# A change to a kernel

A Trainium2 kernel in Tile. Each change is traced through the code before it is run; then its result is given, and at the end why.

## The inputs

From the reference program:

~~~python
kernel_name = 'mk_pixart_seq_d1_seqx_r2_67aa4b'
~~~

The reference program's inputs, by name, type and shape:

~~~text
x: float32 [16, 1024, 512]
ctx_1024: float32 [16, 64, 512]
cond_1024: float32 [16, 512]
L0_xcond_Wq: float32 [512, 512]
L0_xcond_bq: float32 [512]
L0_xcond_Wkv: float32 [512, 1024]
L0_xcond_bkv: float32 [1024]
L0_xcond_Wp: float32 [512, 512]
L0_xcond_bp: float32 [512]
L0_xcond_Wss_q: float32 [512, 1024]
L0_xcond_bss_q: float32 [1024]
L0_xcond_Wss_kv: float32 [512, 1024]
L0_xcond_bss_kv: float32 [1024]
~~~

## The kernel

This version passes the check below.

~~~python
import math
from contextlib import ExitStack
import concourse.bass as bass
import concourse.tile as tile
from concourse import mybir
from concourse._compat import with_exitstack
from concourse.masks import make_identity
F32 = mybir.dt.float32
AF = mybir.ActivationFunctionType
ALU = mybir.AluOpType
AX = mybir.AxisListType
PSUM = bass.MemoryType.PSUM
P = 128
EPS = 1e-5
@with_exitstack
def cross_attention_block(
    ctx: ExitStack,
    tc: tile.TileContext,
    x: bass.AP,
    context: bass.AP,
    cond: bass.AP,
    w_q: bass.AP,
    b_q: bass.AP,
    w_kv: bass.AP,
    b_kv: bass.AP,
    w_p: bass.AP,
    b_p: bass.AP,
    w_ss_q: bass.AP,
    b_ss_q: bass.AP,
    w_ss_kv: bass.AP,
    b_ss_kv: bass.AP,
    out: bass.AP,
):
    nc = tc.nc
    B, LQ, H = x.shape
    LKV = context.shape[1]
    NH = 16
    DH = H // NH
    NC = H // P
    HPC = P // DH
    NPAIR = NH // 2
    TB = 512
    NT = TB // P
    BPB = LQ // TB
    NB = B * BPB
    TPB = LQ // P
    NSLOT = 3
    SCALE = 1.0 / math.sqrt(DH)
    assert H == 512 and 2 * LKV == P and BPB == 2 and NC == 4 and 2 * B * NC <= TB
    const = ctx.enter_context(tc.tile_pool(name="const", bufs=1))
    xpool = ctx.enter_context(tc.tile_pool(name="xpool", bufs=4))
    hpool = ctx.enter_context(tc.tile_pool(name="hpool", bufs=2))
    qpool = ctx.enter_context(tc.tile_pool(name="qpool", bufs=1))
    ppool = ctx.enter_context(tc.tile_pool(name="ppool", bufs=2 * NT))
    apool = ctx.enter_context(tc.tile_pool(name="apool", bufs=3))
    opool = ctx.enter_context(tc.tile_pool(name="opool", bufs=1))
    obpool = ctx.enter_context(tc.tile_pool(name="obpool", bufs=3))
    kvpool = ctx.enter_context(tc.tile_pool(name="kvpool", bufs=1))
    small = ctx.enter_context(tc.tile_pool(name="small", bufs=4))
    ps_s = ctx.enter_context(tc.tile_pool(name="ps_s", bufs=2, space=PSUM))
    ps_m = ctx.enter_context(tc.tile_pool(name="ps_m", bufs=4, space=PSUM))
    def bank(name):
        return ps_m.tile([P, TB], F32, tag="mm", name=name)
    c_sb = const.tile([B, H], F32, name="c_sb")
    nc.sync.dma_start(c_sb, cond)
    NBR = 6 * NC
    brow = const.tile([NBR, P], F32, name="brow")
    at = 0
    for src, n in ((b_ss_q, 2 * NC), (b_ss_kv, 2 * NC), (b_q, NC), (b_kv[0:H], NC)):
        nc.sync.dma_start(brow[at : at + n, :], src.rearrange("(r f) -> r f", f=P))
        at += n
    ctx_tiles, x_tiles = {}, {}
    def load(b):
        if b % 2 == 0:
            t = kvpool.tile([P, H], F32, tag="ctx", name=f"ctx_{b}", bufs=2)
            nc.sync.dma_start(t, context[b : b + 2].rearrange("b k h -> (b k) h"))
            ctx_tiles[b] = t
        for s in range(BPB):
            t = xpool.tile([P, NT, H], F32, tag="x", name=f"x_{b}_{s}")
            nc.sync.dma_start(
                t, x[b, s * TB : (s + 1) * TB, :].rearrange("(t p) h -> p t h", p=P)
            )
            x_tiles[b * BPB + s] = t
    PIECE = 2 * H // 4
    w_ss = {}
    for name, w, eng in (("kv", w_ss_kv, nc.scalar), ("q", w_ss_q, nc.gpsimd)):
        for j in range(4):
            t = ppool.tile([P, NC, PIECE], F32, tag="p", name=f"wss_{name}_{j}")
            eng.dma_start(
                t, w[:, j * PIECE : (j + 1) * PIECE].rearrange("(c p) o -> p c o", p=P)
            )
            w_ss[name, j] = t
    load(0)
    w_kv_sb = const.tile([P, NC, 2 * H], F32, name="w_kv_sb")
    nc.scalar.dma_start(w_kv_sb, w_kv.rearrange("(c p) o -> p c o", p=P))
    w_q_sb = const.tile([P, NC, H], F32, name="w_q_sb")
    nc.gpsimd.dma_start(w_q_sb, w_q.rearrange("(c p) o -> p c o", p=P))
    b_v_sb = const.tile([P, NPAIR, DH], F32, name="b_v_sb")
    b_v = b_kv[H : 2 * H].rearrange("(r two d) -> two r d", two=2, d=DH)
    for j in range(2):
        nc.gpsimd.dma_start(
            b_v_sb[j * LKV : (j + 1) * LKV], b_v[j : j + 1].to_broadcast([LKV, NPAIR, DH])
        )
    b_p_sb = const.tile([P, H], F32, name="b_p_sb")
    nc.gpsimd.dma_start(b_p_sb, b_p.rearrange("(o h) -> o h", o=1).to_broadcast([P, H]))
    w_p_sb = const.tile([P, NC, H], F32, name="w_p_sb")
    nc.gpsimd.dma_start(w_p_sb, w_p.rearrange("(c p) o -> p c o", p=P))
    ident = const.tile([P, P], F32, name="ident")
    make_identity(nc, ident)
    eps_sb = const.tile([P, 1], F32, name="eps_sb")
    nc.vector.memset(eps_sb, EPS)
    k_blk, v_blk = [], []
    for s in range(NSLOT):
        kt = const.tile([P, NC, HPC, LKV], F32, name=f"k_blk{s}")
        nc.vector.memset(kt, 0.0)
        k_blk.append(kt)
        vt = const.tile([P, NPAIR, 2 * DH], F32, name=f"v_blk{s}")
        nc.vector.memset(vt, 0.0)
        v_blk.append(vt)
    pb = bank("pb")
    nc.tensor.transpose(pb[:, :NBR], brow, ident[:NBR, :NBR])
    bias_t = const.tile([P, NBR], F32, name="bias_t")
    nc.vector.tensor_copy(bias_t, pb[:, :NBR])
    bq_t = bias_t[:, 4 * NC : 5 * NC]
    bk_t = bias_t[:, 5 * NC : 6 * NC]
    silu = const.tile([B, H], F32, name="silu")
    nc.scalar.activation(silu, c_sb, AF.Exp, scale=-1.0)
    nc.vector.tensor_scalar_add(silu, silu, 1.0)
    nc.vector.reciprocal(silu, silu)
    nc.vector.tensor_mul(silu, silu, c_sb)
    pc = bank("pc")
    for c in range(NC):
        nc.tensor.transpose(
            pc[:, c * B : (c + 1) * B], silu[:, c * P : (c + 1) * P], ident[:B, :B]
        )
    silu_t = const.tile([P, NC, B], F32, name="silu_t")
    nc.vector.tensor_copy(silu_t.rearrange("p c b -> p (c b)"), pc[:, : NC * B])
    ss = {}
    for name, off in (("kv", 2 * NC), ("q", 0)):
        pss = bank(f"pss_{name}")
        for o in range(2 * NC):
            j, r = divmod(o * P, PIECE)
            for c in range(NC):
                nc.tensor.matmul(
                    pss[:, o * B : (o + 1) * B],
                    lhsT=w_ss[name, j][:, c, r : r + P],
                    rhs=silu_t[:, c, :],
                    start=(c == 0),
                    stop=(c == NC - 1),
                )
        t = const.tile([P, 2 * NC, B], F32, name=f"ss_{name}")
        nc.vector.tensor_tensor(
            t,
            pss[:, : 2 * NC * B].rearrange("p (o b) -> p o b", b=B),
            bias_t[:, off : off + 2 * NC].unsqueeze(2).to_broadcast([P, 2 * NC, B]),
            ALU.add,
        )
        nc.vector.tensor_scalar_add(t[:, :NC, :], t[:, :NC, :], 1.0)
        ss[name] = t
    stats = {}
    def stats_of(b):
        rows = [x_tiles[b * BPB + t // NT][:, t % NT, :] for t in range(TPB)]
        if b % 2 == 0:
            rows.append(ctx_tiles[b])
        n = len(rows)
        mv = small.tile([P, TPB + 1, 2], F32, tag="mv", name=f"mv_{b}")
        for j, r in enumerate(rows):
            bs = small.tile([P, 6], F32, tag="bs", name=f"bs_{b}_{j}")
            nc.vector.bn_stats(bs, r)
            nc.vector.bn_aggr(mv[:, j, :], bs)
        rstd = small.tile([P, TPB + 1], F32, tag="rstd", name=f"rstd_{b}")
        nc.scalar.activation(rstd[:, :n], mv[:, :n, 1], AF.Sqrt, bias=eps_sb)
        nc.vector.reciprocal(rstd[:, :n], rstd[:, :n])
        stats[b] = (mv, rstd)
    def normalise(dst, src, b, j):
        mv, rstd = stats[b]
        nc.vector.tensor_scalar(
            dst, src, mv[:, j, 0:1], rstd[:, j : j + 1], ALU.subtract, ALU.mult
        )
    h_tiles = {}
    def hidden(i):
        b, s = divmod(i, BPB)
        h = hpool.tile([P, NT, H], F32, tag="h", name=f"h_{i}")
        for t in range(NT):
            normalise(h[:, t, :], x_tiles[i][:, t, :], b, s * NT + t)
            nc.gpsimd.tensor_add(x_tiles[i][:, t, :], x_tiles[i][:, t, :], b_p_sb)
        h_tiles[i] = h
    def keys_values(b):
        hk = kvpool.tile([P, H], F32, tag="hk", name=f"hk_{b}")
        normalise(hk, ctx_tiles.pop(b), b, TPB)
        pt = bank(f"pkt_{b}")
        for c in range(NC):
            nc.tensor.transpose(pt[:, c * P : (c + 1) * P], hk[:, c * P : (c + 1) * P], ident)
        xk = kvpool.tile([P, NC, 2, LKV], F32, tag="xk", name=f"xk_{b}")
        ptv = pt.rearrange("p (c j k) -> p c j k", c=NC, j=2)
        sk = ss["kv"]
        for c in range(NC):
            for j in range(2):
                nc.vector.tensor_scalar(
                    xk[:, c, j, :],
                    ptv[:, c, j, :],
                    sk[:, c, b + j : b + j + 1],
                    sk[:, NC + c, b + j : b + j + 1],
                    ALU.mult,
                    ALU.add,
                )
        pk = bank(f"pk_{b}")
        for o in range(NC):
            for c in range(NC):
                nc.tensor.matmul(
                    pk[:, o * P : (o + 1) * P],
                    lhsT=w_kv_sb[:, c, o * P : (o + 1) * P],
                    rhs=xk[:, c, :, :].rearrange("p j k -> p (j k)"),
                    start=(c == 0),
                    stop=(c == NC - 1),
                )
        pkv = pk.rearrange("p (c j k) -> p c j k", c=NC, j=2)
        for j in range(2):
            kt = k_blk[(b + j) % NSLOT]
            for n in range(HPC):
                rows = slice(n * DH, (n + 1) * DH)
                nc.vector.tensor_tensor(
                    kt[rows, :, n, :],
                    pkv[rows, :, j, :],
                    bk_t[rows].unsqueeze(2).to_broadcast([DH, NC, LKV]),
                    ALU.add,
                )
        wv = w_kv_sb[:, :, H : 2 * H].rearrange("p c (r two d) -> p c two r d", two=2, d=DH)
        for j in range(2):
            pv = bank(f"pv_{b}_{j}")
            vt = v_blk[(b + j) % NSLOT]
            for n in range(2):
                rows = slice(n * LKV, (n + 1) * LKV)
                for c in range(NC):
                    nc.tensor.matmul(
                        pv[rows, : NPAIR * DH],
                        lhsT=xk[:, c, j, :],
                        rhs=wv[:, c, n],
                        start=(c == 0),
                        stop=(c == NC - 1),
                    )
            for n in range(2):
                rows = slice(n * LKV, (n + 1) * LKV)
                nc.vector.tensor_tensor(
                    vt[rows, :, n * DH : (n + 1) * DH],
                    pv[rows, : NPAIR * DH].rearrange("p (r d) -> p r d", d=DH),
                    b_v_sb[rows],
                    ALU.add,
                )
    def queries(i):
        b = i // BPB
        h = h_tiles.pop(i)
        sq = ss["q"]
        xt = qpool.tile([P, NC, TB], F32, tag="xt", name=f"xt_{i}")
        for c in range(NC):
            pt = bank(f"pxt_{i}_{c}")
            for t in range(NT):
                nc.tensor.transpose(
                    pt[:, t * P : (t + 1) * P], h[:, t, c * P : (c + 1) * P], ident
                )
            nc.scalar.activation(
                xt[:, c, :],
                pt,
                AF.Identity,
                bias=sq[:, NC + c, b : b + 1],
                scale=sq[:, c, b : b + 1],
            )
        qt = qpool.tile([P, NC, TB], F32, tag="qt", name=f"qt_{i}")
        for o in range(NC):
            pq = bank(f"pq_{i}_{o}")
            for c in range(NC):
                nc.tensor.matmul(
                    pq,
                    lhsT=w_q_sb[:, c, o * P : (o + 1) * P],
                    rhs=xt[:, c, :],
                    start=(c == 0),
                    stop=(c == NC - 1),
                )
            nc.scalar.activation(qt[:, o, :], pq, AF.Identity, bias=bq_t[:, o : o + 1])
        return qt
    def weights(i, t, qt):
        kt = k_blk[(i // BPB) % NSLOT]
        psc = ps_s.tile([P, NH, LKV], F32, tag="sc", name=f"psc_{i}_{t}")
        for c in range(NC):
            nc.tensor.matmul(
                psc[:, c * HPC : (c + 1) * HPC, :].rearrange("p n k -> p (n k)"),
                lhsT=qt[:, c, t * P : (t + 1) * P],
                rhs=kt[:, c, :, :].rearrange("p n k -> p (n k)"),
                start=True,
                stop=True,
            )
        p = ppool.tile([P, NH, LKV], F32, tag="p", name=f"p_{i}_{t}")
        m = small.tile([P, NH], F32, tag="m", name=f"m_{i}_{t}")
        nc.vector.tensor_reduce(m, psc, AX.X, ALU.max)
        nc.vector.tensor_tensor(
            p, psc, m.unsqueeze(2).to_broadcast([P, NH, LKV]), ALU.subtract
        )
        nc.scalar.activation(p, p, AF.Exp, scale=SCALE)
        r = small.tile([P, NH], F32, tag="r", name=f"r_{i}_{t}")
        nc.vector.tensor_reduce(r, p, AX.X, ALU.add)
        nc.vector.reciprocal(r, r)
        nc.gpsimd.tensor_tensor(p, p, r.unsqueeze(2).to_broadcast([P, NH, LKV]), ALU.mult)
        return p
    def output_steps(i, ps):
        b, s = divmod(i, BPB)
        vt = v_blk[b % NSLOT]
        ot = opool.tile([P, NC, TB], F32, tag="ot", name=f"ot_{i}")
        at = {}
        def turn(c):
            a = apool.tile([P, 2, TB], F32, tag="at", name=f"at_{i}_{c}")
            for n in range(2):
                r = 2 * c + n
                pt = bank(f"pat_{i}_{r}")
                for t in range(NT):
                    nc.tensor.transpose(
                        pt[:, t * P : (t + 1) * P],
                        ps[t][:, 2 * r : 2 * r + 2, :].rearrange("p n k -> p (n k)"),
                        ident,
                    )
                nc.scalar.copy(a[:, n, :], pt)
            at[c] = a
        def mix(c):
            po = bank(f"po_{i}_{c}")
            a = at.pop(c)
            for n in range(2):
                nc.tensor.matmul(
                    po[n * 2 * DH : (n + 1) * 2 * DH, :],
                    lhsT=vt[:, 2 * c + n, :],
                    rhs=a[:, n, :],
                    start=True,
                    stop=True,
                )
            nc.vector.tensor_copy(ot[:, c, :], po)
        def project(t):
            pp = bank(f"pp_{i}_{t}")
            for c in range(NC):
                nc.tensor.matmul(
                    pp,
                    lhsT=ot[:, c, t * P : (t + 1) * P],
                    rhs=w_p_sb[:, c, :],
                    start=(c == 0),
                    stop=(c == NC - 1),
                )
            ob = obpool.tile([P, H], F32, tag="ob", name=f"ob_{i}_{t}")
            nc.vector.tensor_add(ob, pp, x_tiles[i][:, t, :])
            at_row = s * TB + t * P
            nc.sync.dma_start(out[b, at_row : at_row + P, :], ob)
        return [
            lambda: (turn(0), turn(1)),
            lambda: (mix(0), turn(2)),
            lambda: (mix(1), turn(3)),
            lambda: (mix(2), mix(3), *[project(t) for t in range(NT)]),
        ]
    stats_of(0)
    keys_values(0)
    hidden(0)
    load(1)
    steps = []
    for i in range(NB + 1):
        if i + 1 < NB:
            if (i + 1) % BPB == 0:
                stats_of((i + 1) // BPB)
            hidden(i + 1)
        if i < NB:
            qt = queries(i)
        ps = []
        for t in range(NT):
            if i < NB:
                ps.append(weights(i, t, qt))
            if steps:
                steps[t]()
        if i < NB:
            steps = output_steps(i, ps)
        x_tiles.pop(i - 1, None)
        nxt = (i + 1) // BPB
        if (i + 1) % BPB == 0 and nxt % 2 == 0 and nxt < B:
            keys_values(nxt)
        if i % BPB == 0 and i > 0 and i // BPB + 1 < B:
            load(i // BPB + 1)
_INS = [
    "x",
    "ctx_1024",
    "cond_1024",
    "L0_xcond_Wq",
    "L0_xcond_bq",
    "L0_xcond_Wkv",
    "L0_xcond_bkv",
    "L0_xcond_Wp",
    "L0_xcond_bp",
    "L0_xcond_Wss_q",
    "L0_xcond_bss_q",
    "L0_xcond_Wss_kv",
    "L0_xcond_bss_kv",
]
_OUTS = [((16, 1024, 512), "float32")]
def kernel(**inputs):
    import numpy as _np
    import concourse.bacc as _bacc
    import concourse.tile as _tile
    from concourse import mybir as _mybir
    from concourse.bass_utils import run_bass_kernel_spmd as _run
    nc = _bacc.Bacc("TRN2", target_bir_lowering=False, num_devices=1)
    arrays, args = {}, []
    for name in _INS:
        a = _np.ascontiguousarray(inputs[name])
        arrays[f"in_{name}_dram"] = a
        args.append(nc.dram_tensor(f"in_{name}_dram", a.shape, _mybir.dt.from_np(a.dtype), kind="ExternalInput").ap())
    for i, (shape, dtype) in enumerate(_OUTS):
        dt = _mybir.dt.from_np(_np.dtype(dtype))
        args.append(nc.dram_tensor(f"out_{i}_dram", shape, dt, kind="ExternalOutput").ap())
    with _tile.TileContext(nc) as tc:
        cross_attention_block(tc, *args)
    r = _run(nc, [arrays], core_ids=[0])
    return r.results[0]["out_0_dram"]
~~~

## The check

Each version is built for the chip and then run in the instruction-level simulator with its race detector on. The run must end, and the outputs must be finite and agree with the reference within bounds. A version can fail by a data race, a semaphore race, a deadlock, NaN or inf, wrong values, a read of memory that it has not written, or a refusal by the build. The simulator fills memory that was never written with NaN and refuses most reads of bytes that still belong to an earlier tile. Tile gives a tile its slot at its first write; tiles of one tag take their slots in the order in which the code first writes them, while other ready work may be reordered; a deadlock over slots is found when the kernel is built.

## Change 1, to the kernel above

~~~diff
--- before.py
+++ after.py
@@ -38,27 +38,26 @@
     DH = H // NH
     NC = H // P
     HPC = P // DH
-    NPAIR = NH // 2
     TB = 512
     NT = TB // P
     BPB = LQ // TB
     NB = B * BPB
-    TPB = LQ // P
-    NSLOT = 3
+    NJ = TB // 32
     SCALE = 1.0 / math.sqrt(DH)
-    assert H == 512 and 2 * LKV == P and BPB == 2 and NC == 4 and 2 * B * NC <= TB
+    assert H == 512 and 2 * LKV == P and BPB == 2 and NC == 4 and HPC == 4 and B == 16
     const = ctx.enter_context(tc.tile_pool(name="const", bufs=1))
-    xpool = ctx.enter_context(tc.tile_pool(name="xpool", bufs=4))
+    xpool = ctx.enter_context(tc.tile_pool(name="xpool", bufs=6))
     hpool = ctx.enter_context(tc.tile_pool(name="hpool", bufs=2))
     qpool = ctx.enter_context(tc.tile_pool(name="qpool", bufs=1))
-    ppool = ctx.enter_context(tc.tile_pool(name="ppool", bufs=2 * NT))
-    apool = ctx.enter_context(tc.tile_pool(name="apool", bufs=3))
-    opool = ctx.enter_context(tc.tile_pool(name="opool", bufs=1))
+    big = ctx.enter_context(tc.tile_pool(name="big", bufs=4))
+    rpool = ctx.enter_context(tc.tile_pool(name="rpool", bufs=2))
+    opool = ctx.enter_context(tc.tile_pool(name="opool", bufs=3))
     obpool = ctx.enter_context(tc.tile_pool(name="obpool", bufs=3))
     kvpool = ctx.enter_context(tc.tile_pool(name="kvpool", bufs=1))
-    small = ctx.enter_context(tc.tile_pool(name="small", bufs=4))
+    small = ctx.enter_context(tc.tile_pool(name="small", bufs=3))
     ps_s = ctx.enter_context(tc.tile_pool(name="ps_s", bufs=2, space=PSUM))
     ps_m = ctx.enter_context(tc.tile_pool(name="ps_m", bufs=4, space=PSUM))
+    ctx.enter_context(tc.manual_schedule())
     def bank(name):
         return ps_m.tile([P, TB], F32, tag="mm", name=name)
     c_sb = const.tile([B, H], F32, name="c_sb")
@@ -70,53 +69,45 @@
         nc.sync.dma_start(brow[at : at + n, :], src.rearrange("(r f) -> r f", f=P))
         at += n
     ctx_tiles, x_tiles = {}, {}
-    def load(b):
-        if b % 2 == 0:
-            t = kvpool.tile([P, H], F32, tag="ctx", name=f"ctx_{b}", bufs=2)
-            nc.sync.dma_start(t, context[b : b + 2].rearrange("b k h -> (b k) h"))
-            ctx_tiles[b] = t
-        for s in range(BPB):
-            t = xpool.tile([P, NT, H], F32, tag="x", name=f"x_{b}_{s}")
-            nc.sync.dma_start(
-                t, x[b, s * TB : (s + 1) * TB, :].rearrange("(t p) h -> p t h", p=P)
-            )
-            x_tiles[b * BPB + s] = t
-    PIECE = 2 * H // 4
+    def load_context(b):
+        t = kvpool.tile([P, H], F32, tag="ctx", name=f"ctx_{b}", bufs=2)
+        nc.sync.dma_start(t, context[b : b + 2].rearrange("b k h -> (b k) h"))
+        ctx_tiles[b] = t
+    def load_x(i):
+        b, s = divmod(i, BPB)
+        t = xpool.tile([P, NT, H], F32, tag="x", name=f"x_{i}")
+        nc.sync.dma_start(t, x[b, s * TB : (s + 1) * TB, :].rearrange("(t p) h -> p t h", p=P))
+        x_tiles[i] = t
+    load_context(0)
     w_ss = {}
-    for name, w, eng in (("kv", w_ss_kv, nc.scalar), ("q", w_ss_q, nc.gpsimd)):
-        for j in range(4):
-            t = ppool.tile([P, NC, PIECE], F32, tag="p", name=f"wss_{name}_{j}")
-            eng.dma_start(
-                t, w[:, j * PIECE : (j + 1) * PIECE].rearrange("(c p) o -> p c o", p=P)
-            )
+    for name, w, eng in (("kv", w_ss_kv, nc.scalar), ("q", w_ss_q, nc.sync)):
+        for j in range(2):
+            t = big.tile([P, NC, H], F32, tag="big", name=f"wss_{name}_{j}")
+            eng.dma_start(t, w[:, j * H : (j + 1) * H].rearrange("(c p) o -> p c o", p=P))
             w_ss[name, j] = t
-    load(0)
+    load_x(0)
     w_kv_sb = const.tile([P, NC, 2 * H], F32, name="w_kv_sb")
     nc.scalar.dma_start(w_kv_sb, w_kv.rearrange("(c p) o -> p c o", p=P))
     w_q_sb = const.tile([P, NC, H], F32, name="w_q_sb")
-    nc.gpsimd.dma_start(w_q_sb, w_q.rearrange("(c p) o -> p c o", p=P))
-    b_v_sb = const.tile([P, NPAIR, DH], F32, name="b_v_sb")
-    b_v = b_kv[H : 2 * H].rearrange("(r two d) -> two r d", two=2, d=DH)
-    for j in range(2):
-        nc.gpsimd.dma_start(
-            b_v_sb[j * LKV : (j + 1) * LKV], b_v[j : j + 1].to_broadcast([LKV, NPAIR, DH])
-        )
+    nc.sync.dma_start(w_q_sb, w_q.rearrange("(c p) o -> p c o", p=P))
+    load_x(1)
+    b_v_sb = const.tile([P, H], F32, name="b_v_sb")
+    nc.scalar.dma_start(b_v_sb, b_kv[H : 2 * H].rearrange("(o h) -> o h", o=1).to_broadcast([P, H]))
     b_p_sb = const.tile([P, H], F32, name="b_p_sb")
-    nc.gpsimd.dma_start(b_p_sb, b_p.rearrange("(o h) -> o h", o=1).to_broadcast([P, H]))
+    nc.scalar.dma_start(b_p_sb, b_p.rearrange("(o h) -> o h", o=1).to_broadcast([P, H]))
     w_p_sb = const.tile([P, NC, H], F32, name="w_p_sb")
-    nc.gpsimd.dma_start(w_p_sb, w_p.rearrange("(c p) o -> p c o", p=P))
+    nc.scalar.dma_start(w_p_sb, w_p.rearrange("(c p) o -> p c o", p=P))
+    for i in range(2, 5):
+        load_x(i)
     ident = const.tile([P, P], F32, name="ident")
     make_identity(nc, ident)
     eps_sb = const.tile([P, 1], F32, name="eps_sb")
     nc.vector.memset(eps_sb, EPS)
-    k_blk, v_blk = [], []
-    for s in range(NSLOT):
-        kt = const.tile([P, NC, HPC, LKV], F32, name=f"k_blk{s}")
-        nc.vector.memset(kt, 0.0)
-        k_blk.append(kt)
-        vt = const.tile([P, NPAIR, 2 * DH], F32, name=f"v_blk{s}")
-        nc.vector.memset(vt, 0.0)
-        v_blk.append(vt)
+    fold = const.tile([P, 2, 32], F32, name="fold")
+    nc.vector.memset(fold, 0.0)
+    for g in range(4):
+        rows = slice(32 * g, 32 * g + 32)
+        nc.vector.tensor_copy(fold[rows, g // 2, :], ident[rows, rows])
     pb = bank("pb")
     nc.tensor.transpose(pb[:, :NBR], brow, ident[:NBR, :NBR])
     bias_t = const.tile([P, NBR], F32, name="bias_t")
@@ -136,118 +127,139 @@
     silu_t = const.tile([P, NC, B], F32, name="silu_t")
     nc.vector.tensor_copy(silu_t.rearrange("p c b -> p (c b)"), pc[:, : NC * B])
     ss = {}
-    for name, off in (("kv", 2 * NC), ("q", 0)):
+    def scale_shift(name, off):
+        W = 2 * P
         pss = bank(f"pss_{name}")
-        for o in range(2 * NC):
-            j, r = divmod(o * P, PIECE)
-            for c in range(NC):
+        for c in range(NC):
+            for p in range(4):
                 nc.tensor.matmul(
-                    pss[:, o * B : (o + 1) * B],
-                    lhsT=w_ss[name, j][:, c, r : r + P],
-                    rhs=silu_t[:, c, :],
+                    pss[32 * p : 32 * p + B, :W],
+                    lhsT=silu_t[:, c, :],
+                    rhs=w_ss[name, p // 2][:, c, (p % 2) * W : (p % 2 + 1) * W],
                     start=(c == 0),
                     stop=(c == NC - 1),
                 )
+        rows = const.tile([P, W], F32, name=f"ssr_{name}")
+        nc.vector.memset(rows, 0.0)
+        for p in range(4):
+            nc.vector.tensor_copy(rows[32 * p : 32 * p + B, :], pss[32 * p : 32 * p + B, :W])
+        pst = bank(f"pst_{name}")
+        for s in range(2):
+            nc.tensor.transpose(pst[:, s * P : (s + 1) * P], rows[:, s * P : (s + 1) * P], ident)
         t = const.tile([P, 2 * NC, B], F32, name=f"ss_{name}")
         nc.vector.tensor_tensor(
-            t,
-            pss[:, : 2 * NC * B].rearrange("p (o b) -> p o b", b=B),
-            bias_t[:, off : off + 2 * NC].unsqueeze(2).to_broadcast([P, 2 * NC, B]),
+            t.rearrange("f (p s) b -> f s p b", s=2),
+            pst[:, : 2 * P].rearrange("f (s p b) -> f s p b", s=2, p=4)[:, :, :, :B],
+            bias_t[:, off : off + 2 * NC]
+            .rearrange("f (p s) -> f s p", s=2)
+            .unsqueeze(3)
+            .to_broadcast([P, 2, 4, B]),
             ALU.add,
         )
         nc.vector.tensor_scalar_add(t[:, :NC, :], t[:, :NC, :], 1.0)
         ss[name] = t
-    stats = {}
-    def stats_of(b):
-        rows = [x_tiles[b * BPB + t // NT][:, t % NT, :] for t in range(TPB)]
-        if b % 2 == 0:
-            rows.append(ctx_tiles[b])
-        n = len(rows)
-        mv = small.tile([P, TPB + 1, 2], F32, tag="mv", name=f"mv_{b}")
+    def stats_rows(rows, mv, at):
         for j, r in enumerate(rows):
-            bs = small.tile([P, 6], F32, tag="bs", name=f"bs_{b}_{j}")
+            bs = small.tile([P, 6], F32, tag="bs", name="bs")
             nc.vector.bn_stats(bs, r)
-            nc.vector.bn_aggr(mv[:, j, :], bs)
-        rstd = small.tile([P, TPB + 1], F32, tag="rstd", name=f"rstd_{b}")
-        nc.scalar.activation(rstd[:, :n], mv[:, :n, 1], AF.Sqrt, bias=eps_sb)
-        nc.vector.reciprocal(rstd[:, :n], rstd[:, :n])
-        stats[b] = (mv, rstd)
-    def normalise(dst, src, b, j):
-        mv, rstd = stats[b]
-        nc.vector.tensor_scalar(
-            dst, src, mv[:, j, 0:1], rstd[:, j : j + 1], ALU.subtract, ALU.mult
+            nc.vector.bn_aggr(mv[:, at + j, :], bs)
+    def rstd_of(mv, n, tag):
+        rstd = small.tile([P, 2, n], F32, tag=f"rstd{tag}", name=f"rstd{tag}")
+        nc.scalar.activation(rstd[:, 0, :], mv[:, :, 1], AF.Sqrt, bias=eps_sb)
+        nc.vector.reciprocal(rstd[:, 0, :], rstd[:, 0, :])
+        nc.vector.scalar_tensor_tensor(
+            rstd[:, 1, :], mv[:, :, 0], -1.0, rstd[:, 0, :], ALU.mult, ALU.mult
+        )
+        return rstd
+    q_mv, q_rstd, kv_rstd = {}, {}, {}
+    def q_stats(i):
+        b, s = divmod(i, BPB)
+        if s == 0:
+            q_mv[b] = small.tile([P, BPB * NT, 2], F32, tag="mvq", name=f"mvq_{b}")
+        stats_rows([x_tiles[i][:, t, :] for t in range(NT)], q_mv[b], s * NT)
+        if s == BPB - 1:
+            q_rstd[b] = rstd_of(q_mv.pop(b), BPB * NT, "q")
+    def kv_stats(b):
+        mv = small.tile([P, 1, 2], F32, tag="mvk", name=f"mvk_{b}")
+        stats_rows([ctx_tiles[b]], mv, 0)
+        kv_rstd[b] = rstd_of(mv, 1, "k")
+    def normalise(dst, src, rstd, j):
+        nc.scalar.activation(
+            dst, src, AF.Identity, bias=rstd[:, 1, j : j + 1], scale=rstd[:, 0, j : j + 1]
         )
     h_tiles = {}
     def hidden(i):
         b, s = divmod(i, BPB)
         h = hpool.tile([P, NT, H], F32, tag="h", name=f"h_{i}")
         for t in range(NT):
-            normalise(h[:, t, :], x_tiles[i][:, t, :], b, s * NT + t)
+            normalise(h[:, t, :], x_tiles[i][:, t, :], q_rstd[b], s * NT + t)
             nc.gpsimd.tensor_add(x_tiles[i][:, t, :], x_tiles[i][:, t, :], b_p_sb)
         h_tiles[i] = h
-    def keys_values(b):
+    k_tiles, v_tiles, xk_tiles = {}, {}, {}
+    def context_features(b):
         hk = kvpool.tile([P, H], F32, tag="hk", name=f"hk_{b}")
-        normalise(hk, ctx_tiles.pop(b), b, TPB)
+        normalise(hk, ctx_tiles.pop(b), kv_rstd.pop(b), 0)
         pt = bank(f"pkt_{b}")
         for c in range(NC):
             nc.tensor.transpose(pt[:, c * P : (c + 1) * P], hk[:, c * P : (c + 1) * P], ident)
-        xk = kvpool.tile([P, NC, 2, LKV], F32, tag="xk", name=f"xk_{b}")
-        ptv = pt.rearrange("p (c j k) -> p c j k", c=NC, j=2)
+        xk = kvpool.tile([P, NC, P], F32, tag="xk", name=f"xk_{b}")
         sk = ss["kv"]
         for c in range(NC):
             for j in range(2):
-                nc.vector.tensor_scalar(
-                    xk[:, c, j, :],
-                    ptv[:, c, j, :],
-                    sk[:, c, b + j : b + j + 1],
-                    sk[:, NC + c, b + j : b + j + 1],
-                    ALU.mult,
-                    ALU.add,
-                )
+                at = c * P + j * LKV
+                nc.scalar.activation(
+                    xk[:, c, j * LKV : (j + 1) * LKV],
+                    pt[:, at : at + LKV],
+                    AF.Identity,
+                    scale=sk[:, c, b + j : b + j + 1],
+                    bias=sk[:, NC + c, b + j : b + j + 1],
+                )
+        xk_tiles[b] = xk
+    def keys(b):
+        xk = xk_tiles[b]
         pk = bank(f"pk_{b}")
         for o in range(NC):
             for c in range(NC):
                 nc.tensor.matmul(
                     pk[:, o * P : (o + 1) * P],
                     lhsT=w_kv_sb[:, c, o * P : (o + 1) * P],
-                    rhs=xk[:, c, :, :].rearrange("p j k -> p (j k)"),
+                    rhs=xk[:, c, :],
                     start=(c == 0),
                     stop=(c == NC - 1),
                 )
-        pkv = pk.rearrange("p (c j k) -> p c j k", c=NC, j=2)
+        kt = kvpool.tile([P, NC, P], F32, tag="kt", name=f"kt_{b}", bufs=2)
+        nc.vector.tensor_tensor(
+            kt,
+            pk.rearrange("p (c k) -> p c k", c=NC),
+            bk_t.unsqueeze(2).to_broadcast([P, NC, P]),
+            ALU.add,
+        )
         for j in range(2):
-            kt = k_blk[(b + j) % NSLOT]
-            for n in range(HPC):
-                rows = slice(n * DH, (n + 1) * DH)
+            k_tiles[b + j] = kt[:, :, j * LKV : (j + 1) * LKV]
+    def values(b):
+        xk = xk_tiles.pop(b)
+        pv = bank(f"pv_{b}")
+        for c in range(NC):
+            nc.tensor.matmul(
+                pv,
+                lhsT=xk[:, c, :],
+                rhs=w_kv_sb[:, c, H : 2 * H],
+                start=(c == 0),
+                stop=(c == NC - 1),
+            )
+        for j in range(2):
+            vt = kvpool.tile([P, 2, P], F32, tag="vt", name=f"vt_{b + j}", bufs=4)
+            src = slice(j * LKV, (j + 1) * LKV)
+            for n in range(2):
                 nc.vector.tensor_tensor(
-                    kt[rows, :, n, :],
-                    pkv[rows, :, j, :],
-                    bk_t[rows].unsqueeze(2).to_broadcast([DH, NC, LKV]),
+                    vt[n * LKV : (n + 1) * LKV],
+                    pv[src].rearrange("p (u n f) -> p n u f", u=2, n=2)[:, n],
+                    b_v_sb[src].rearrange("p (u n f) -> p n u f", u=2, n=2)[:, n],
                     ALU.add,
                 )
-        wv = w_kv_sb[:, :, H : 2 * H].rearrange("p c (r two d) -> p c two r d", two=2, d=DH)
-        for j in range(2):
-            pv = bank(f"pv_{b}_{j}")
-            vt = v_blk[(b + j) % NSLOT]
-            for n in range(2):
-                rows = slice(n * LKV, (n + 1) * LKV)
-                for c in range(NC):
-                    nc.tensor.matmul(
-                        pv[rows, : NPAIR * DH],
-                        lhsT=xk[:, c, j, :],
-                        rhs=wv[:, c, n],
-                        start=(c == 0),
-                        stop=(c == NC - 1),
-                    )
-            for n in range(2):
-                rows = slice(n * LKV, (n + 1) * LKV)
-                nc.vector.tensor_tensor(
-                    vt[rows, :, n * DH : (n + 1) * DH],
-                    pv[rows, : NPAIR * DH].rearrange("p (r d) -> p r d", d=DH),
-                    b_v_sb[rows],
-                    ALU.add,
-                )
-    def queries(i):
+            v_tiles[b + j] = vt
+    xt_tiles, qt_tiles = {}, {}
+    def features(i):
         b = i // BPB
         h = h_tiles.pop(i)
         sq = ss["q"]
@@ -265,118 +277,197 @@
                 bias=sq[:, NC + c, b : b + 1],
                 scale=sq[:, c, b : b + 1],
             )
-        qt = qpool.tile([P, NC, TB], F32, tag="qt", name=f"qt_{i}")
-        for o in range(NC):
-            pq = bank(f"pq_{i}_{o}")
-            for c in range(NC):
+        xt_tiles[i] = xt
+    def queries(i, o):
+        xt = xt_tiles[i]
+        if o == 0:
+            qt_tiles[i] = qpool.tile([P, NC, TB], F32, tag="qt", name=f"qt_{i}")
+        pq = bank(f"pq_{i}_{o}")
+        for c in range(NC):
+            nc.tensor.matmul(
+                pq,
+                lhsT=w_q_sb[:, c, o * P : (o + 1) * P],
+                rhs=xt[:, c, :],
+                start=(c == 0),
+                stop=(c == NC - 1),
+            )
+        nc.scalar.activation(qt_tiles[i][:, o, :], pq, AF.Identity, bias=bq_t[:, o : o + 1])
+    halves = {}
+    def scores(i, u):
+        kt, qt = k_tiles[i // BPB], qt_tiles[i]
+        pss = []
+        for e in range(2):
+            pss.append(ps_s.tile([P, 2, TB], F32, tag="s", name=f"ps_{i}_{u}_{e}"))
+        for n in range(2):
+            for r in range(HPC):
+                rows = slice(32 * r, 32 * r + 32)
                 nc.tensor.matmul(
-                    pq,
-                    lhsT=w_q_sb[:, c, o * P : (o + 1) * P],
-                    rhs=xt[:, c, :],
-                    start=(c == 0),
-                    stop=(c == NC - 1),
-                )
-            nc.scalar.activation(qt[:, o, :], pq, AF.Identity, bias=bq_t[:, o : o + 1])
-        return qt
-    def weights(i, t, qt):
-        kt = k_blk[(i // BPB) % NSLOT]
-        psc = ps_s.tile([P, NH, LKV], F32, tag="sc", name=f"psc_{i}_{t}")
-        for c in range(NC):
-            nc.tensor.matmul(
-                psc[:, c * HPC : (c + 1) * HPC, :].rearrange("p n k -> p (n k)"),
-                lhsT=qt[:, c, t * P : (t + 1) * P],
-                rhs=kt[:, c, :, :].rearrange("p n k -> p (n k)"),
-                start=True,
-                stop=True,
-            )
-        p = ppool.tile([P, NH, LKV], F32, tag="p", name=f"p_{i}_{t}")
-        m = small.tile([P, NH], F32, tag="m", name=f"m_{i}_{t}")
-        nc.vector.tensor_reduce(m, psc, AX.X, ALU.max)
-        nc.vector.tensor_tensor(
-            p, psc, m.unsqueeze(2).to_broadcast([P, NH, LKV]), ALU.subtract
-        )
-        nc.scalar.activation(p, p, AF.Exp, scale=SCALE)
-        r = small.tile([P, NH], F32, tag="r", name=f"r_{i}_{t}")
-        nc.vector.tensor_reduce(r, p, AX.X, ALU.add)
-        nc.vector.reciprocal(r, r)
-        nc.gpsimd.tensor_tensor(p, p, r.unsqueeze(2).to_broadcast([P, NH, LKV]), ALU.mult)
-        return p
-    def output_steps(i, ps):
-        b, s = divmod(i, BPB)
-        vt = v_blk[b % NSLOT]
-        ot = opool.tile([P, NC, TB], F32, tag="ot", name=f"ot_{i}")
-        at = {}
-        def turn(c):
-            a = apool.tile([P, 2, TB], F32, tag="at", name=f"at_{i}_{c}")
-            for n in range(2):
-                r = 2 * c + n
-                pt = bank(f"pat_{i}_{r}")
-                for t in range(NT):
-                    nc.tensor.transpose(
-                        pt[:, t * P : (t + 1) * P],
-                        ps[t][:, 2 * r : 2 * r + 2, :].rearrange("p n k -> p (n k)"),
-                        ident,
-                    )
-                nc.scalar.copy(a[:, n, :], pt)
-            at[c] = a
-        def mix(c):
-            po = bank(f"po_{i}_{c}")
-            a = at.pop(c)
-            for n in range(2):
-                nc.tensor.matmul(
-                    po[n * 2 * DH : (n + 1) * 2 * DH, :],
-                    lhsT=vt[:, 2 * c + n, :],
-                    rhs=a[:, n, :],
+                    pss[r // 2][n * LKV : (n + 1) * LKV, r % 2, :],
+                    lhsT=kt[rows, 2 * u + n, :],
+                    rhs=qt[rows, 2 * u + n, :],
                     start=True,
                     stop=True,
                 )
-            nc.vector.tensor_copy(ot[:, c, :], po)
-        def project(t):
-            pp = bank(f"pp_{i}_{t}")
-            for c in range(NC):
+        m = small.tile([P, HPC, NJ], F32, tag="m", name=f"m_{i}_{u}")
+        s_sb = big.tile([P, HPC, TB], F32, tag="big", name=f"s_{i}_{u}")
+        for e in range(2):
+            nc.vector.tensor_reduce(
+                m[:, 2 * e : 2 * e + 2, :],
+                pss[e].rearrange("p r (j a) -> p r j a", a=32),
+                AX.X,
+                ALU.max,
+                apply_transpose=True,
+            )
+        for e in (1, 0):
+            nc.scalar.copy(s_sb[:, 2 * e : 2 * e + 2, :], pss[e])
+        halves[i, u] = {"m": m, "p": s_sb}
+    def shift(i, u):
+        d = halves[i, u]
+        m, s_sb = d.pop("m"), d["p"]
+        other = small.tile([P, HPC, NJ], F32, tag="mo", name=f"mo_{i}_{u}")
+        for g in range(4):
+            nc.scalar.copy(
+                other[32 * (g ^ 1) : 32 * (g ^ 1) + 32], m[32 * g : 32 * g + 32]
+            )
+        nc.vector.tensor_max(m, m, other)
+        mb = big.tile([P, HPC, TB], F32, tag="big", name=f"mb_{i}_{u}")
+        nc.vector.transpose(
+            mb.rearrange("p r q -> p (r q)"),
+            m.rearrange("p r j -> p (r j)").unsqueeze(2).to_broadcast([P, HPC * NJ, 32]),
+        )
+        nc.gpsimd.tensor_tensor(s_sb, s_sb, mb, ALU.subtract)
+    def weights(i, u):
+        p = halves[i, u]["p"]
+        nc.scalar.activation(p, p, AF.Exp, scale=SCALE)
+    def sums(i, u):
+        d = halves[i, u]
+        l = small.tile([P, HPC, NJ], F32, tag="l", name=f"l_{i}_{u}")
+        nc.vector.tensor_reduce(
+            l,
+            d["p"].rearrange("p r (j a) -> p r j a", a=32),
+            AX.X,
+            ALU.add,
+            apply_transpose=True,
+        )
+        d["l"] = l
+    def inverses(i, u):
+        d = halves[i, u]
+        l = d.pop("l")
+        pl = bank(f"pl_{i}_{u}")
+        for n in range(2):
+            for r in range(HPC):
                 nc.tensor.matmul(
-                    pp,
-                    lhsT=ot[:, c, t * P : (t + 1) * P],
-                    rhs=w_p_sb[:, c, :],
-                    start=(c == 0),
-                    stop=(c == NC - 1),
-                )
-            ob = obpool.tile([P, H], F32, tag="ob", name=f"ob_{i}_{t}")
-            nc.vector.tensor_add(ob, pp, x_tiles[i][:, t, :])
-            at_row = s * TB + t * P
-            nc.sync.dma_start(out[b, at_row : at_row + P, :], ob)
-        return [
-            lambda: (turn(0), turn(1)),
-            lambda: (mix(0), turn(2)),
-            lambda: (mix(1), turn(3)),
-            lambda: (mix(2), mix(3), *[project(t) for t in range(NT)]),
-        ]
-    stats_of(0)
-    keys_values(0)
+                    pl[32 * r : 32 * r + 32, n * NJ : (n + 1) * NJ],
+                    lhsT=fold[:, n, :],
+                    rhs=l[:, r, :],
+                    start=True,
+                    stop=True,
+                )
+        v = small.tile([P, 2 * NJ], F32, tag="v", name=f"v_{i}_{u}")
+        nc.vector.reciprocal(v, pl[:, : 2 * NJ])
+        vb = rpool.tile([P, 2, TB], F32, tag="vb", name=f"vb_{i}_{u}")
+        nc.vector.transpose(
+            vb.rearrange("p n q -> p (n q)"),
+            v.unsqueeze(2).to_broadcast([P, 2 * NJ, 32]),
+        )
+        d["vb"] = vb
+    ot_tiles = {}
+    def mix(i, u):
+        d = halves.pop((i, u))
+        p, vb, vt = d["p"], d["vb"], v_tiles[i // BPB]
+        po = [bank(f"po_{i}_{u}_{n}") for n in range(2)]
+        for r in range(HPC):
+            for n in range(2):
+                rows = slice(n * LKV, (n + 1) * LKV)
+                nc.tensor.matmul(
+                    po[n][32 * r : 32 * r + 32, :],
+                    lhsT=vt[rows, u, 32 * r : 32 * r + 32],
+                    rhs=p[rows, r, :],
+                    start=True,
+                    stop=True,
+                )
+        ot = opool.tile([P, 2, TB], F32, tag="ot", name=f"ot_{i}_{u}")
+        for n in range(2):
+            nc.vector.tensor_mul(ot[:, n, :], po[n], vb[:, n, :])
+        ot_tiles[i, u] = ot
+    def project(i, t):
+        b, s = divmod(i, BPB)
+        pp = bank(f"pp_{i}_{t}")
+        for c in range(NC):
+            nc.tensor.matmul(
+                pp,
+                lhsT=ot_tiles[i, c // 2][:, c % 2, t * P : (t + 1) * P],
+                rhs=w_p_sb[:, c, :],
+                start=(c == 0),
+                stop=(c == NC - 1),
+            )
+        ob = obpool.tile([P, H], F32, tag="ob", name=f"ob_{i}_{t}")
+        nc.vector.tensor_add(ob, pp, x_tiles[i][:, t, :])
+        at_row = s * TB + t * P
+        nc.sync.dma_start(out[b, at_row : at_row + P, :], ob)
+        if t == NT - 1:
+            x_tiles.pop(i)
+    scale_shift("kv", 2 * NC)
+    kv_stats(0)
+    context_features(0)
+    scale_shift("q", 0)
+    q_stats(0)
+    q_stats(1)
     hidden(0)
-    load(1)
-    steps = []
+    features(0)
+    keys(0)
+    values(0)
     for i in range(NB + 1):
-        if i + 1 < NB:
-            if (i + 1) % BPB == 0:
-                stats_of((i + 1) // BPB)
+        now, last, nxt = i < NB, i > 0, i + 1 < NB
+        if now:
+            if i % 4 == 0 and i // 2 + 2 < B:
+                load_context(i // 2 + 2)
+            queries(i, 0)
+        if last:
+            sums(i - 1, 1)
+            inverses(i - 1, 1)
+        if nxt:
             hidden(i + 1)
-        if i < NB:
-            qt = queries(i)
-        ps = []
-        for t in range(NT):
-            if i < NB:
-                ps.append(weights(i, t, qt))
-            if steps:
-                steps[t]()
-        if i < NB:
-            steps = output_steps(i, ps)
-        x_tiles.pop(i - 1, None)
-        nxt = (i + 1) // BPB
-        if (i + 1) % BPB == 0 and nxt % 2 == 0 and nxt < B:
-            keys_values(nxt)
-        if i % BPB == 0 and i > 0 and i // BPB + 1 < B:
-            load(i // BPB + 1)
+        if now:
+            queries(i, 1)
+            scores(i, 0)
+        if last:
+            mix(i - 1, 1)
+        if now:
+            shift(i, 0)
+            queries(i, 2)
+            if i % 2 == 0 and i + 3 < NB:
+                q_stats(i + 2)
+                q_stats(i + 3)
+            queries(i, 3)
+            weights(i, 0)
+            scores(i, 1)
+        if last:
+            project(i - 1, 0)
+        if now:
+            sums(i, 0)
+            shift(i, 1)
+        if last:
+            project(i - 1, 1)
+        if nxt:
+            features(i + 1)
+        if now:
+            inverses(i, 0)
+            weights(i, 1)
+        if last:
+            project(i - 1, 2)
+        if now and i % 4 == 2 and i // 2 + 1 < B:
+            kv_stats(i // 2 + 1)
+            context_features(i // 2 + 1)
+        if now and i % 4 == 3 and i // 2 + 1 < B:
+            keys(i // 2 + 1)
+            values(i // 2 + 1)
+        if last:
+            project(i - 1, 3)
+        if now:
+            mix(i, 0)
+            if i + 5 < NB:
+                load_x(i + 5)
 _INS = [
     "x",
     "ctx_1024",
~~~

### Trace

1. Hunks in order.
 - Pools: xpool goes 4→6; ppool, apool and the k_blk/v_blk constants go; `big` (4) and `rpool` (2) come; opool goes 1→3; small goes 4→3; `tc.manual_schedule()` is entered.
 - Loads: split into `load_context` and `load_x`; w_ss goes in halves into tag "big"; gpsimd DMAs move to sync and scalar.
 - `fold` [P,2,32] replaces the block constants.
 - `scale_shift`: silu becomes stationary, rows land at partitions 32p, then two transposes.
 - Stats, normalise on ScalarE, `context_features`, `keys`, `values`.
 - `scores`, `shift`, `weights`, `sums`, `inverses`, `mix`, `project`, plus a new main loop.

2. PSUM. A ps_s tile [P,2,512] fp32 is 4 KiB, two banks; two buffers give 4 banks. ps_m has 4 banks. Total 8, which fits exactly.

3. SBUF in KiB per partition.
 - const: c_sb 2, brow 0.5, w_kv 16, w_q 8, b_v 2, b_p 2, w_p 8, ident 0.5, fold 0.25, silu 2, ssr 2×1, ss 2×0.5, and small items: about 45.
 - xpool 6×8=48; hpool 16; qpool xt+qt 16; big 4×8=32; rpool 2×4=8; opool 3×4=12; obpool 3×2=6.
 - kvpool: ctx 4, hk 2, xk 2, kt 2×2=4, vt 4×1=4, so 16.
 - small: m, mo, l 3×0.25 each, the rest tiny: about 3.
 - Sum about 202 against about 208 usable. The margin is near 6 KiB, so bytes follow.
 - const bytes: 2048+512+16384+8192+2048+2048+8192+512+4(eps)+256+bias_t 96+2048+silu_t 256+2×1024+2×512 = 45668, with padding of eps and bias about 45.8k.
 - Others: 49152+16384+16384+32768+8192+12288+6144+16384 = 157696. small, three each: m 256, mo 256, l 256, v 128, mvq 64, mvk 8, bs 24, rstdq 64, rstdk 8; with each padded to 128 at most that is 1408×3 = 4224.
 - Total about 207.7k bytes = 202.8 KiB, against about 208 KiB. It fits by about 5 KiB.

4. `scale_shift`. Output `pss[32p:32p+16, :256]`, lhsT `silu_t[:, c, :]` [128,16], rhs 256 columns of w_ss half p//2 at (p%2)*256: the global column is 256p. Does interleaving four groups (c outer, p inner) in one bank break accumulation? Each start clears bits in its own quadrant only, as the Trainium skill's PSUM page says of the zero region, and each p is a distinct quadrant. Safe. Rows 16..31 of each quadrant are never read, as only `32p:32p+B` is copied and `rows` is memset to 0. Transposing column block s gives pst[f, s*128+32p+b] = value at column 256p+128s+f, so o = 2p+s. The view `t "f (p s) b -> f s p b"` has o=2p+s; `"f (s p b)"` with p=4 gives b=32, cut to 16. The bias is permuted the same way. Matches.

5. Statistics. `rstd[:,1] = (mean*-1)*rstd`; Identity(scale*x+bias) = (x-mean)*rstd. `rstd_of(mv, 8, "q")` runs only at s==1, after both halves are written. mvk [P,1,2] is fully written. Closed.

6. Keys. `kt[P, c, j*64+k]` = k at feature c*128+p for context b+j; the bias broadcast [P,4,128] is right. Head 4c+r sits on rows 32r of chunk c. Values: pv[j*64+k, feature] with both batches stacked; `vt[n*64.., u, f]` from `pv "(u n f)"[:, n]`: feature u*256+n*128+f, chunk 2u+n. The input rows start at j*64 and the output rows at n*64. Do the inputs disagree in quadrant? pv[src] is PSUM and b_v_sb[src] SBUF, both from j*64. One SBUF tensor input only, so the two-SBUF-quadrant hang cannot apply. An output at a different partition start from the input is allowed for 64 lanes at 0/64; the earlier code shows no shifted write, yet the skill's held() model judges input and output quadrants separately, so differing starts are contemplated.

7. Scores. `pss[r//2][n*64:+64, r%2, :]` = lhsT kt[rows, 2u+n, :] (K=32, M=64), rhs qt[rows, 2u+n, :], N=512, one bank. Row tile 32r, column tile 64n. Do different row tiles write one bank and quadrant? Bank (e, r%2) is written only by row tile r, for n=0 and n=1, that is, the same row tile and different quadrants. Each r owns a bank. Start with each quadrant pair is clean. Partition n*64+k is key k of head 4(2u+n)+r. A row tile of 96 for K=32 is listed among 0/32/64/96. Closed.

8. Max. `tensor_reduce(..., apply_transpose=True)` on [P,2,16,32] into m[:, 2 heads, 16]. Which meaning? A 32×32 block transpose then a reduce over the inner axis gives, for query a at partition 32g+a, the max over the 32 keys of quadrant g, for each block j. So m[32g+a, r, j] = max over keys in quadrant g of query 32j+a. `other` swaps quadrants g and g^1, i.e. the two halves of each 64-key head. The max then covers all 64 keys. `tensor_max(m, m, other)` starts at partition 0 for both. `vector.transpose` of m broadcast 32 times: in block (r,j), input [a, x]=m[a,r,j] becomes out [x, a]=m[a,r,j], so mb[32g+x, r, 32j+a] is the max for query 32j+a. Correct alignment. Is the broadcast zero-stride input accepted by transpose, and apply_transpose with fp32? The Trainium skill gives a 32×32 transpose mode and does not state a dtype limit or these arguments; the printed code shows nothing against them. The reduce output is 32 elements over 1024 inputs per partition, the shape the view promises.

9. `sums` gives l[32g+a, r, j] as partial sums over quadrant g. `fold[32g+x, g//2, x]`=1. `pl[32r+a, n*16+j]` = l[64n+a]+l[64n+32+a] for head r: lhsT `fold[:, n, :]` [128,32], rhs `l[:, r, :]` [128,16]. K=128, column tile 32r. Bank sharing: n=0 and n=1 in the same quadrant, disjoint columns, each a single start+stop. The second start clears bits, not data. Safe. v = 1/pl on all 128 rows × 32 columns, all written. vb[32r+x, n, 32j+a] = inverse for head r of chunk n. `mix`: po[n][32r+d, q] is head r of chunk 2u+n; row tile 64n for K=64. po[n] is a separate bank for each n, so row tiles 0 and 64 use different banks. ot = po*vb. Chunk c = 2u+n is read as `ot_tiles[i, c // 2][:, c % 2]`. Right.

10. `fold` copies: `ident[rows, rows]` to the same rows; the make_identity block diagonal is an identity of 32. Right.

11. Slots and order under manual_schedule, taken as program order. "big" has 4 slots: four wss tiles first. Per i: s(i,0) in scores, mb(i,0) in shift, s(i,1), mb(i,1). Allocations come in the order s0, mb0, s1, mb1. When s(i,0) is written, s(i-1,0) has had its last read in `mix(i-1,0)` at the end of i-1: earlier. s(i-1,1) is last read by mix(i-1,1), written before scores(i,1). mb slots release after the subtract. wss_q is used before the loop. No wait on a later instruction.
 - mm has 4 slots: mix holds 2 at a time, each consumed in the same function. scale_shift holds pss and pst. Fine.
 - ps_s: two tiles per scores, released by reduce and copy within it.
 - ot, 3 slots: ot(i,0) at the end of i, ot(i,1) in i+1, ot(i+1,0) at the end of i+1 after project(i,3). At most 3 alive.
 - vb, 2: inverses(i,0) then mix(i,0); inverses(i,1) then mix. Fine.

12. x slots, 6: loads 0..4 up front, load_x(i+5) at the end of i. Trip 0 loads x5 into the sixth slot. Trip 1 loads x6 into x0's slot: project(0,3) ran earlier in trip 1. Trip 2 loads x7 after project(1,3). Fine. q_stats(i+2), (i+3) at i even: x3 is loaded up front, and at i=2, x5 was loaded at the end of trip 0. `x_tiles` keys exist. hidden(i+1) at i=1 needs q_rstd[1], computed at i=0. gpsimd adds b_p into x after the statistics: q_stats(2,3) at trip 0 precede hidden(2) at trip 1. Good. i=NB-2=30: i+3=33, skipped; i=28 covers 30 and 31.
 - rstdq, 3 buffers, alive for one b at a time. mvq, 3. Fine.
 - h, 2 buffers; xt, 1: features(i+1) writes xt after queries(i,3). qt, 1: queries(i+1,0) writes after scores(i,1). Fine.

13. Context. load_context(2) at i=0, (4) at i=4, ... i//2+2 at i=24 is 14; at i=28, 16 fails. kv_stats(i//2+1) at i=2 → 2, i=6 → 4; at i=30, 16, skipped. ctx has 2 slots: ctx_4 at i=4 takes ctx_0's slot, already popped. keys(2) at i=3: kt has 2 slots, kt_0 still live only within i=3, scores(3,1) done; values(2) allocates vt_2, vt_3 in slots 3 and 4. values(4) at i=7 writes vt_4 in vt_0's slot: free. But mix(3,1) runs in trip 4 with v_tiles[1], still held. Good. xk is single: context_features(2) at i=2, released at i=3.

14. DMA ordering on sync: load_x(2..4) depend on no compute and find free slots. Store waits sit before loads, and a store depends only on earlier work. `load_context(i//2+2)` at the trip start depends on earlier kv work. No cycle in program order.

15. PSUM collisions across engines: ps_s read by VectorE reduce (e=0,1) then ScalarE copy (e=1,0). Are concurrent VectorE and ScalarE reads of one bank possible? They touch one tile; the Tile tracker serialises same-bank pairs of two engines. ScalarE copying e=1 while VectorE is on e=1 waits. Closed by dependency tracking.

16. Engine legality. `nc.gpsimd.tensor_tensor(s_sb, s_sb, mb)` is SBUF only. ScalarE copy of `other` crosses quadrants, 32 lanes at quadrant starts. GpSimd's consecutive tensor_adds hit the same core's partitions. NaN: `other` is fully written by g=0..3, since g^1 covers all. Exp input is at most 0, and 0 at the maximum, so each sum over a head's 64 keys is at least 1.

17. Forecast. The wiring, slots and layouts close. The riskiest access is the transposed reduce into `m` with its spread through `vector.transpose` of a zero-step operand; the line that closes its meaning is the consistent use of `l` with `fold`. What remains open is builder acceptance of `apply_transpose` on max and add, and of the broadcast transpose, where the Trainium skill does not say. A pass is expected, with refusal by the build as the runner-up.

Verdict before the run: it passes the check (chance of passing: 77 in 100).

### Result

The version passed the check. It also gave the right result on a Trainium2 chip.

## Why change 1 passed

A near version deadlocked:

~~~text
DeadlockException: Deadlock detected!
Tile x_7_707 (needed by I-708, InstDMACopy from kernel.py::79) is waiting for a slot of tag 'x' of pool 'xpool' (bufs=6); all of that tag's slots are held by x_1_116, x_2_124, x_3_126, x_4_332, x_5_334, x_6_705.
Tile ob_1_3_945 (needed by I-946, InstTensorTensor from kernel.py::405) is waiting for a slot of tag 'ob' of pool 'obpool' (bufs=3); all of that tag's slots are held by ob_1_0_847, ob_1_1_866, ob_1_2_913.
If the tiles on a line above must be live at the same time, raise bufs= for their tag or give some of them another tag.
  line 503, in kernel: with _tile.TileContext(nc) as tc:
~~~

From that version to this one:

~~~diff
--- before.py
+++ after.py
@@ -98,6 +98,6 @@
     w_p_sb = const.tile([P, NC, H], F32, name="w_p_sb")
     nc.scalar.dma_start(w_p_sb, w_p.rearrange("(c p) o -> p c o", p=P))
-    load_x(2)
-    load_x(3)
+    for i in range(2, 5):
+        load_x(i)
     ident = const.tile([P, P], F32, name="ident")
     make_identity(nc, ident)
@@ -421,7 +421,4 @@
         now, last, nxt = i < NB, i > 0, i + 1 < NB
         if now:
-            if i % 2 == 0 and i + 5 < NB:
-                load_x(i + 4)
-                load_x(i + 5)
             if i % 4 == 0 and i // 2 + 2 < B:
                 load_context(i // 2 + 2)
@@ -470,4 +467,6 @@
         if now:
             mix(i, 0)
+            if i + 5 < NB:
+                load_x(i + 5)
 _INS = [
     "x",
~~~

The tightest place is the sync queue, which carries both the `load_x` DMAs and the output stores, with six `x` slots and three `ob` slots. In the near version trip 2 opened with `load_x(i + 4)` and `load_x(i + 5)`. x6 took x0's slot. x7 then needed x1's slot, which is free only after the `nc.vector.tensor_add(ob, pp, x_tiles[i][:, t, :])` of `project(1, 3)`, later in that same trip.

The stores of `ob_1_0`, `ob_1_1` and `ob_1_2` stand behind x7's load on sync, so their slots stay held. `ob_1_3` finds none, its add never runs, and x1 is never released. The message prints both ends: x_7 waiting on x_1 to x_6, and `ob_1_3` waiting on the other three. That the stores queue behind the load is read from the code.

In the passing version `for i in range(2, 5)` preloads x4, and `load_x(i + 5)` closes each trip, after `project(i-1, 3)`. At trip 2, x7 follows the project that frees x1. Live tiles are then x(i) to x(i+5), six in all. The deciding rule, from code and message: under a fixed order, a load waiting for a slot must not precede, on its queue, the stores that its release depends on.

The trace in hindsight. Step 12 decided it: "Trip 2 loads x7 after project(1,3)" is the exact order that the near version lacked, and step 14 closed the sync queue in general terms, though without tracing the `ob` slots.

One false figure, step 3: "1408×3 = 4224". Padded to 128, the nine tags give 3×256 + 6×128 = 1536, so 4608. The total becomes 208128 of about 212,800 bytes, leaving about 4,700; the fit stands.

Step 11 rested on the guess that `manual_schedule` keeps program order. The result settles step 17's doubts over `apply_transpose` and the broadcast transpose: the build accepted both and the values were right, on the chip too.

To carry over. When loads and stores share one DMA queue under a fixed order, check for each prefetch that the last reader of the slot it takes, and every store that reader waits for, is written before the prefetch.
